# A change to a kernel

A Trainium2 kernel in raw Bass. Each change is traced through the code before it is run; then its result is given, and at the end why.

## The inputs

From the reference program:

~~~python
kernel_name = 'mk_gnn_resnorm_d2_gnn_r32_5162a4'
~~~

The reference program's inputs, by name, type and shape:

~~~text
x: float32 [50000, 128]
src: int32 [25000]
dst: int32 [25000]
edge_attr_128: float32 [25000, 128]
L0_gnn_Wl0: float32 [128, 128]
L0_gnn_bl0: float32 [128]
L0_gnn_Wr0: float32 [128, 128]
L0_gnn_Wl1: float32 [128, 128]
L0_gnn_bl1: float32 [128]
L0_gnn_Wr1: float32 [128, 128]
L0_gnn_Wl2: float32 [128, 128]
L0_gnn_bl2: float32 [128]
L0_gnn_Wr2: float32 [128, 128]
L1_gnn_Wq: float32 [128, 128]
L1_gnn_Wk: float32 [128, 128]
L1_gnn_Wv: float32 [128, 128]
L1_gnn_Wek: float32 [128, 128]
L1_gnn_Wev: float32 [128, 128]
L1_gnn_W_exp: float32 [8, 8]
L1_gnn_W_out: float32 [128, 128]
~~~

## The kernel

This version passes the check below. Parts that the changes do not touch are left out, as marked.

~~~python
from contextlib import ExitStack
import concourse.bass as bass
from concourse import mybir
F32 = mybir.dt.float32
I32 = mybir.dt.int32
BF16 = mybir.dt.bfloat16
ALU = mybir.AluOpType
ACT = mybir.ActivationFunctionType
P = 128
TPC = 4
CH = P * TPC
U = 8
LINE = 256
SORT = P * LINE
LOGN = SORT.bit_length() - 1
EPS = 1e-5
RESET = -1e38
FAR = float(1 << 20)
class At:
    def __init__(self, phase, j, u, last=False, per=U):
        self.phase, self.j, self.u, self.last, self.per = phase, j, u, last, per
    def index(self):
        return self.j * self.per + self.u
    def slot(self, n):
        return self.u % n
    def use(self, n):
        return self.j * (self.per // n) + self.u // n
    def before(self):
        return At(self.phase, self.j, self.u - 1)
    def later(self, phase, chunks):
        return At(phase, self.j, self.u + chunks, self.last)
    def item(self, n, i):
        return At(self.phase, self.j, self.u * n + i, self.last and i == n - 1, self.per * n)
    def chunk(self, n):
        return At(self.phase, self.j, self.u // n, self.last, self.per // n)
class Signal:
    def __init__(self, semaphore, name, buffers, by, phases, credit=None):
        self.n = buffers if by % 16 == 0 else 1
        self.sems = [semaphore(f"{name}{i}") for i in range(self.n)]
        self.buffers, self.by, self.phases = buffers, by, phases
        self.credit = (1 if self.n > 1 else 3 * U) if credit is None else credit
    def _had(self, phase, slot, whole):
        had = 0
        for name, chunks in self.phases:
            if name == phase and not whole:
                break
            had += -(-(chunks - slot) // self.n)
            if name == phase:
                break
        return had
    def of(self, c):
        return self.sems[c.slot(self.n)]
    def after(self, c, ago=0):
        assert ago % self.n == 0
        return (c.use(self.n) + (self._had(c.phase, c.slot(self.n), False) + 1 - ago // self.n + self.credit)) * self.by
    def free(self, c):
        return self.after(c, self.buffers)
    def earlier(self, eng, c, chunks):
        for slot in range(self.n):
            had = self._had(c.phase, slot, False) + -(-(chunks - 1 - slot) // self.n)
            eng.wait_ge(self.sems[slot], (had + self.credit) * self.by)
    def end(self, eng, phase):
        for slot in range(self.n):
            eng.wait_ge(self.sems[slot], (self._had(phase, slot, True) + self.credit) * self.by)
def run(eng, phase, stages, count, to_end=True):
    lead = max(n for n, _ in stages)
    whole = (count - 1 - lead) // U
    def single(s):
        for n, f in stages:
            if 0 <= s + n < count:
                f(At(phase, (s + n) // U, (s + n) % U, to_end and s + n == count - 1))
    for s in range(-lead, 0):
        single(s)
    with eng.Fori(0, whole) as j:
        for u in range(U):
            for n, f in stages:
                f(At(phase, j, u + n))
    for s in range(whole * U, count):
        single(s)
def take(ap, start, n):
    return ap[start:start + n] if isinstance(start, int) else ap[bass.ds(start, n)]
def take_cols(ap, start, n):
    return ap[:, start:start + n] if isinstance(start, int) else ap[:, bass.ds(start, n)]
def by_tile(ap):
    return ap.rearrange("p (t d) -> p t d", t=TPC)
def gnn_kernel(nc, x, src, dst, ea, Wl0, bl0, Wr0, Wl1, bl1, Wr1, Wl2, bl2, Wr2,
               Wq, Wk, Wv, Wek, Wev, Wexp, Wout, out):
    N, D = x.shape
    E = src.shape[0]
    H = Wexp.shape[0]
    HD = D // H
    NC = -(-E // CH)
    NN = -(-N // CH)
    FIRST = NN - NC
    EP = NC * CH
    XW = D + 4
    HALF = N // 2
    MAG0, SRC0 = 128, 512
    assert D == P and N <= 50432 and E < 1 << 15 and EP <= SORT and NN == 2 * NC
    def dram(name, shape, dt=F32):
        return nc.dram_tensor(name, shape, dt, kind="Internal").ap()
    xe = dram("x_with_lookup", (N, XW))
# ... lines 103 to 109 left out
    with ExitStack() as ctx:
        def sb(name, shape, dt=F32):
            return ctx.enter_context(nc.sbuf_tensor(name, shape, dt))
        def sem(name):
            return ctx.enter_context(nc.semaphore(name))
        bank = [ctx.enter_context(nc.psum_tensor(f"bank{i}", [P, CH], F32)) for i in range(8)]
# ... lines 116 to 132 left out
        def part(shape, dt=F32):
            n = 1
            for k in shape:
                n *= k
            ap = hsrc[:, carved[0]:carved[0] + n]
            carved[0] += n
            names = " ".join("abcd"[:len(shape)])
            if len(shape) > 1:
                ap = ap.rearrange(f"p ({names}) -> p {names}", **dict(zip("abcd", shape[:-1])))
            return ap if dt == F32 else ap.bitcast(dt)
# ... lines 143 to 146 left out
        V = [part([2, LINE]) for _ in range(2)]
# ... lines 148 to 156 left out
        col_f = sb("col_f", [P, 2, LINE])
        col_i = sb("col_i", [P, 6, LINE], I32)
        lookup = sb("lookup", [P, LINE], I32)
        XB = part([4, TPC, XW])
        dsti = sb("dsti", [P, 4, TPC], I32)
        XN = sb("XN", [P, U, TPC, D])
        EB = XN[:, :, :, :].rearrange("p s t d -> p (s t d)")[:, 0:4 * TPC * XW].rearrange("p (s t d) -> p s t d", s=4, t=TPC)
        GX = sb("GX", [P, U, TPC, XW])
        idx_a = sb("idx_a", [P, U, TPC], I32)
        idx_b = sb("idx_b", [P, U, TPC], I32)
        idx_c = sb("idx_c", [P, U, TPC], I32)
        idx_d = sb("idx_d", [P, U, TPC], I32)
        lval = sb("lval", [P, U, TPC])
# ... lines 170 to 181 left out
        PL = part([U, 3, TPC, D])
        carved[0] = 0
        GP = part([U, TPC, D])
        GD = part([U, TPC, D])
# ... lines 186 to 199 left out
        W_FILES = [Wl0, Wr0, Wl1, Wr1, Wl2, Wr2, Wv, Wout, Wq, Wk, Wek, Wev]
        T_L, T_R, T_V, T_VO, T_NOUT = (0, 2, 4), (1, 3, 5), 6, 7, 8
        V_SRC_A, V_DST_A, V_PUT_A, V_ID_B, V_SRC_B, V_PUT_B, V_POS, V_INV = range(8)
# ... lines 203 to 226 left out
        def signal(name, buffers, by, phases, credit=None):
            signals.append(Signal(sem, name, buffers, by, phases, credit))
            return signals[-1]
        XE, EA, LK = [("xe", NN)], [("mean1", NC)], [("lk", NC)]
# ... lines 231 to 233 left out
        MEANS = [(f"mean{i}", NC) for i in range(3)]
        CHAIN = [("dense", NN), ("dst", NC)]
        NODES = [("dense", NN), ("attend", NN)]
        NORM = [("dense", NN), ("dst", NC), ("attend", 3 * NC)]
        DST, ATT, REST = [("dst", NC)], [("attend", NC)], [("rest", NC)]
        ATT2, ATT3 = [("attend", 2 * NC)], [("attend", 3 * NC)]
        POOLED = [("lk", NC), *MEANS, ("dst", NC)]
        idx_ready = signal("idx_ready", U, 1, POOLED + ATT)
        put_ready = signal("put_ready", U, 1, DST + REST)
        gathered = signal("gathered", U, 64, MEANS + DST + ATT, 0)
        m_turned = signal("m_turned", 2, 1, MEANS)
# ... lines 245 to 253 left out
        t_done, t_kept = signal("t_done", 2, 1, CHAIN), signal("t_kept", 2, 1, CHAIN)
# ... lines 255 to 285 left out
        def norm_slot(c):
            return c.slot(3 if c.phase == "attend" else 2)
        def normed_by(c):
            if c.phase != "attend":
                return n_done, c, 2
            if c.u % 3 == 1:
                return n_done, c.chunk(3), 1
            return n_node, c.chunk(3).item(2, c.u % 3 // 2), 2
        def wait_normed(eng, c):
            sig, what, _ = normed_by(c)
            eng.wait_ge(sig.of(what), sig.after(what))
        def wait_norm_slot(eng, c):
            sig, what, ago = normed_by(c)
            eng.wait_ge(sig.of(what), sig.after(what, ago))
        def hold(eng, name):
            eng.sem_inc(held[name], 1)
        def file_rows(table, rows, c):
            return take(table, rows - CH if c.last else c.index() * CH, CH).rearrange("(q t) d -> q t d", t=TPC)
        def sorted_rows(table, c):
            return take(table, c.index() * CH, CH).rearrange("(t q) d -> q t d", q=P)
        def on_all(row, c):
            return take(row, c.index() * CH, CH).rearrange("(a n) -> a n", a=1).to_broadcast([P, CH])
        def second(f):
            return lambda c: f(c.later("dense", FIRST))
# ... lines 310 to 321 left out
        def _(sp):
# ... lines 323 to 356 left out
            def x_load(c):
                sp.wait_ge(added.of(c), added.after(c, U))
                sp.dma_start(XN[:, c.slot(U), :, :], file_rows(x, N, c)).then_inc(x_in.of(c), 16)
            def x_store(c):
                if c.last:
                    x_out.earlier(sp, c, NN)
                sp.wait_ge(n_done.of(c), n_done.after(c))
                sp.dma_start(file_rows(xp, N, c), normed[:, c.slot(4), :, :]).then_inc(x_out.of(c), 16)
            run(sp, "dense", [(7, x_load), (0, x_store)], FIRST, to_end=False)
            def flag_load(c):
                sig = m_seg if c.phase != "attend" else a_step1
                sp.wait_ge(sig.of(c), sig.after(c, 4))
                sp.dma_start(flag[:, c.slot(4), :], on_all(reset_row if c.phase == "attend" else same_row, c)).then_inc(flag_in.of(c), 16)
            def prod_store(c):
                sp.wait_ge(m_scaled.of(c), m_scaled.after(c))
                hold(sp, "sp")
                sp.dma_start(sorted_rows(prod_table[int(c.phase[-1])], c), prod[:, c.slot(4), :, :]).then_inc(m_stored.of(c), 16)
            def ea_load(c):
                s = c.slot(4)
                sp.wait_ge(ea_out.of(c), ea_out.free(c))
                hold(sp, "sp")
                sp.dma_start(EB[:, s, :, 0:D], file_rows(ea, E, c)).then_inc(ea_in.of(c), 16)
                sp.dma_start(dsti[:, s, :], take(dst, E - CH if c.last else c.index() * CH, CH).rearrange("(q t) -> q t", t=TPC)).then_inc(ea_in.of(c), 16)
            def ea_store(c):
                if c.last:
                    ea_out.earlier(sp, c, NC)
                sp.wait_ge(ea_in.of(c), ea_in.after(c))
                hold(sp, "sp")
                sp.wait_ge(ea_dst.of(c), ea_dst.after(c))
                hold(sp, "sp")
                sp.dma_start(file_rows(eae, E, c), EB[:, c.slot(4), :, :]).then_inc(ea_out.of(c), 16)
# ... lines 388 to 392 left out
            def pl_load(c):
                sp.wait_ge(u2_done.of(c), u2_done.after(c, U))
                hold(sp, "sp")
                sp.wait_ge(added.of(c), added.after(c, U))
                hold(sp, "sp")
                for i in range(3):
                    sp.dma_start(PL[:, c.slot(U), i, :, :], sorted_rows(prod_table[i], c)).then_inc(pl_in.of(c), 16)
            run(sp, "dst", [(0, pl_load)], NC)
            put_done.end(sp, "dst")
            def node_load(half):
                def f(c):
                    node, item = c.item(2, half), c.item(3, 2 * half)
                    sp.wait_ge(added.of(item), added.after(item, 3 * U // 2))
                    sp.dma_start(XN[:, node.slot(U), :, :], file_rows(xp, N, node)).then_inc(x_in.of(node), 16)
                return f
            def att_store(i):
                def f(c):
                    item = c.item(3, i)
                    if item.last:
                        x_out.earlier(sp, item, 3 * NC)
                    wait_normed(sp, item)
                    to = sorted_rows(attended, c) if i == 1 else file_rows(out, N, c.item(2, i // 2))
                    sp.dma_start(to, normed[:, item.slot(4), :, :]).then_inc(x_out.of(item), 16)
                return f
            ea_out.end(sp, "mean1")
            run(sp, "attend", [(3, flag_load), (2, node_load(0)), (2, node_load(1)), (0, att_store(0)),
                               (0, att_store(1)), (0, att_store(2))], NC)
            x_out.end(sp, "attend")
            def rest_load(c):
                sp.wait_ge(put_free.of(c), put_free.after(c, U))
                hold(sp, "sp")
                sp.dma_start(XN[:, c.slot(U), :, :], sorted_rows(attended, c)).then_inc(x_in.of(c), 16)
            run(sp, "rest", [(0, rest_load)], NC)
            put_done.end(sp, "rest")
            sp.sem_inc(all_out, 1)
        @block.gpsimd
        def _(pool):
# ... lines 430 to 432 left out
            pool.affine_select(out=ident[:, :], in_=ident[:, :], compare_op=ALU.not_equal, fill=1.0, base=0,
                               pattern=[[-1, P]], channel_multiplier=1).then_inc(pool_const, 1)
            pool.iota(pos[:, :], pattern=[[1, LINE]], base=0, channel_multiplier=LINE).then_inc(pool_const, 1)
            for s in range(4):
                pool.memset(XB[:, s, :, D:XW], float(EP)).then_inc(pool_const, 1)
            pool.wait_ge(pool_const, 7)
            def stage(ap, signal_, buf):
                def f(c):
                    pool.tensor_copy(buf[:, c.slot(U), :], take_cols(ap, c.index() * TPC, TPC)).then_inc(signal_.of(c), 1)
                return f
            def gather(buf, table, idx, width, c, sig):
                for t in range(TPC):
                    pool.indirect_dma_start(buf[:, c.slot(U), t, 0:width], None, table,
                                            bass.IndirectOffsetOnAxis(ap=idx[:, c.slot(U), t:t + 1], axis=0)).then_inc(sig.of(c), 16)
            pool.wait_ge(cols_ready, 1)
            pool.wait_ge(rows_out, 32)
            xe_out.end(pool, "xe")
            def lk_stage(c):
                pool.tensor_copy(lval[:, c.slot(4), :], take_cols(col_f[:, 0, :], c.index() * TPC, TPC))
                pool.tensor_copy(idx_a[:, c.slot(4), :], take_cols(col_i[:, V_PUT_A, :], c.index() * TPC, TPC)).then_inc(idx_ready.of(c), 1)
            def lk_put(c):
                pool.wait_ge(idx_ready.of(c), idx_ready.after(c))
                hold(pool, "pool")
                for t in range(TPC):
                    pool.indirect_dma_start(xe, bass.IndirectOffsetOnAxis(ap=idx_a[:, c.slot(4), t:t + 1], axis=0),
                                            lval[:, c.slot(4), t:t + 1], None, element_offset=D,
                                            bounds_check=N - 1, oob_is_err=False).then_inc(put_done.of(c), 16)
            def lk_settle(c):
                pool.wait_ge(put_done.of(c), put_done.after(c))
                hold(pool, "pool")
            run(pool, "lk", [(0, lk_settle), (3, lk_stage), (2, lk_put)], NC)
            put_done.end(pool, "lk")
            def mean_stage(c):
                pool.wait_ge(m_turned.of(c), m_turned.after(c, U))
                cols = col_i[:, V_SRC_A, :] if c.phase == "mean0" else lookup[:, :]
                pool.tensor_copy(idx_a[:, c.slot(U), :], take_cols(cols, c.index() * TPC, TPC)).then_inc(idx_ready.of(c), 1)
            def mean_gather(c):
                pool.wait_ge(idx_ready.of(c), idx_ready.after(c))
                pool.wait_ge(m_turned.of(c), m_turned.after(c, U))
                if c.phase == "mean0":
                    pool.wait_ge(m_look.of(c), m_look.free(c))
                hold(pool, "pool")
                if c.phase == "mean0":
                    gather(GX, xe, idx_a, XW, c, gathered)
                else:
                    gather(GX, prod_table[int(c.phase[-1]) - 1], idx_a, D, c, gathered)
            for i in range(3):
                if i:
                    m_look.end(pool, "mean0")
                    m_stored.end(pool, f"mean{i - 1}")
                    pool.wait_ge(zero_out, 16 * 6)
                run(pool, f"mean{i}", [(1, mean_stage), (0, mean_gather)], NC)
            def dst_stage(c):
                pool.wait_ge(t_done.of(c), t_done.after(c, U))
                hold(pool, "pool")
                pool.tensor_copy(idx_a[:, c.slot(U), :], take_cols(col_i[:, V_DST_A, :], c.index() * TPC, TPC)).then_inc(idx_ready.of(c), 1)
            def dst_gather(c):
                pool.wait_ge(idx_ready.of(c), idx_ready.after(c))
                pool.wait_ge(added.of(c), added.after(c, U))
                hold(pool, "pool")
                gather(GX, x, idx_a, D, c, gathered)
            def put_stage(c):
                cols = col_i[:, V_PUT_A if c.phase == "dst" else V_PUT_B, :]
                pool.tensor_copy(idx_b[:, c.slot(U), :], take_cols(cols, c.index() * TPC, TPC)).then_inc(put_ready.of(c), 1)
            def put(c):
                pool.wait_ge(put_ready.of(c), put_ready.after(c))
                if c.phase == "dst":
                    pool.wait_ge(n_done.of(c), n_done.after(c))
                    table, rows = xp, normed[:, c.slot(4), :, :]
                else:
                    pool.wait_ge(x_in.of(c), x_in.after(c))
                    table, rows = out, XN[:, c.slot(U), :, :]
                hold(pool, "pool")
                for t in range(TPC):
                    pool.indirect_dma_start(table,
                                            bass.IndirectOffsetOnAxis(ap=idx_b[:, c.slot(U), t:t + 1], axis=0),
                                            rows[:, t, :], None,
                                            bounds_check=N - 1, oob_is_err=False).then_inc(put_done.of(c), 16)
            def settle(c):
                pool.wait_ge(put_done.of(c), put_done.after(c))
                hold(pool, "pool")
                pool.sem_inc(put_free.of(c), 1)
            m_turned.end(pool, "mean2")
            x_out.end(pool, "dense")
            run(pool, "dst", [(8, dst_stage), (7, dst_gather), (2, put_stage), (1, put), (0, settle)], NC)
            put_done.end(pool, "dst")
            ea_out.end(pool, "mean1")
            def rows_used(c):
                item = c.item(3, 2)
                pool.wait_ge(a_turned.of(item), a_turned.after(item, 3 * U))
            def att_stage(c):
                rows_used(c)
                hold(pool, "pool")
                pool.tensor_copy(idx_c[:, c.slot(U), :], take_cols(col_i[:, V_SRC_B, :], c.index() * TPC, TPC))
                pool.tensor_copy(idx_a[:, c.slot(U), :], take_cols(col_i[:, V_ID_B, :], c.index() * TPC, TPC)).then_inc(idx_ready.of(c), 1)
            def att_gather(c):
                item = c.item(3, 1)
                pool.wait_ge(idx_ready.of(c), idx_ready.after(c))
                rows_used(c)
                pool.wait_ge(dst_idx.of(c), dst_idx.free(c))
                pool.wait_ge(added.of(item), added.after(item, 3 * U))
                hold(pool, "pool")
                gather(GX, eae, idx_a, XW, c, ea_got)
                gather(GP, xp, idx_c, D, c, gathered)
            def att_dst(c):
                pool.wait_ge(ea_got.of(c), ea_got.after(c))
                rows_used(c)
                hold(pool, "pool")
                pool.tensor_copy(idx_d[:, c.slot(U), :], GX[:, c.slot(U), :, D:D + 1].rearrange("p t a -> p (t a)")).then_inc(dst_idx.of(c), 1)
                pool.wait_ge(dst_idx.of(c), dst_idx.after(c))
                hold(pool, "pool")
                gather(GD, xp, idx_d, D, c, dst_got)
            run(pool, "attend", [(9, att_stage), (8, att_gather), (6, att_dst)], NC)
            x_out.end(pool, "attend")
            run(pool, "rest", [(3, put_stage), (2, put), (0, settle)], NC)
            put_done.end(pool, "rest")
        @block.tensor
        def _(pe):
            def turn_in(dst, src):
                return pe.transpose(dst, src, ident[0:src.shape[0], 0:src.shape[0]])
            pe.wait_ge(pool_const, 7)
            pe.wait_ge(w_loaded, 16 * len(W_FILES))
# ... lines 555 to 581 left out
            def rows_turned(rows, c):
                pe.wait_ge(t_kept.of(c), t_kept.after(c, 1))
                for t in range(TPC):
                    last = turn_in(bank[0][:, t * P:(t + 1) * P], rows[:, c.slot(U), t, 0:D])
                last.then_inc(t_done.of(c), 1)
            def chain_t(c):
                if c.phase == "dst":
                    pe.wait_ge(gathered.of(c), gathered.after(c))
                    rows_turned(GX, c)
                else:
                    pe.wait_ge(x_in.of(c), x_in.after(c))
                    rows_turned(XN, c)
            def layer(i, c, psum, before, kept_before, done, kept):
                pe.wait_ge(kept_before.of(c), kept_before.after(c))
                pe.wait_ge(kept.of(c), kept.after(c, 1))
                dst_phase = c.phase == "dst"
                last = pe.matmul(psum[:, :], wt[:, T_R[i], :], before[:, c.slot(2), :], start=True, stop=not dst_phase)
                if dst_phase:
                    pe.wait_ge(pl_in.of(c), pl_in.after(c))
                    for t in range(TPC):
                        last = pe.matmul(psum[:, t * P:(t + 1) * P], PL[:, c.slot(U), i, t, :], ident[:, :],
                                         start=False, stop=t == TPC - 1)
                last.then_inc(done.of(c), 1)
            def chain_1(c):
                layer(0, c, bank[1], h0, t_kept, u1_done, u1_kept)
            def chain_2(c):
                layer(1, c, bank[2], h1, u1_kept, u2_done, u2_kept)
            def chain_y(c):
                pe.wait_ge(u2_kept.of(c), u2_kept.after(c))
                pe.wait_ge(added.of(c), added.free(c))
                y = bank[6 + c.slot(2)]
                pe.matmul(y[:, :], ones3[:, :], b2row[:, :, :].rearrange("k t d -> k (t d)"), start=True, stop=False)
                for t in range(TPC):
                    last = pe.matmul(y[:, t * P:(t + 1) * P], h2[:, c.slot(2), t * P:(t + 1) * P], wt[:, T_R[2], :],
                                     start=False, stop=t == TPC - 1)
                last.then_inc(y_done.of(c), 1)
            chain = [(3, chain_t), (2, chain_1), (1, chain_2), (0, chain_y)]
            run(pe, "dense", chain, FIRST, to_end=False)
            def mean_turn(c):
# ... lines 621 to 626 left out
                else:
                    i = int(c.phase[-1]) - 1
                    pe.matmul(psum[:, :], wt[:, T_R[i], :], take_cols(hsrc, c.index() * CH, CH), start=True, stop=False)
                    for t in range(TPC):
                        last = pe.matmul(psum[:, t * P:(t + 1) * P], GX[:, c.slot(U), t, 0:D], ident[:, :],
                                         start=False, stop=t == TPC - 1)
                last.then_inc(m_turned.of(c), 1)
            def mean_prod(c):
                pe.wait_ge(m_seg.of(c), m_seg.after(c))
                pe.wait_ge(m_scaled.of(c), m_scaled.free(c))
                for t in range(TPC):
                    last = pe.matmul(bank[3 + c.slot(2)][:, t * P:(t + 1) * P], seg[:, c.slot(2), t * P:(t + 1) * P],
                                     wt[:, T_L[int(c.phase[-1])], :], start=True, stop=True)
                last.then_inc(m_prod.of(c), 1)
# ... lines 641 to 650 left out
            def att_turn(i):
                rows, sig = ((GX, ea_got), (GP, gathered), (GD, dst_got))[i]
                def f(c):
                    item = c.item(3, i)
                    pe.wait_ge(sig.of(c), sig.after(c))
                    pe.wait_ge(a_kept.of(item), a_kept.free(item))
                    for t in range(TPC):
                        last = turn_in(bank[0][:, t * P:(t + 1) * P], rows[:, c.slot(U), t, 0:D])
                    last.then_inc(a_turned.of(item), 1)
                return f
            def node_turn(half):
                def f(c):
                    node = c.item(2, half)
                    pe.wait_ge(x_in.of(node), x_in.after(node))
                    pe.wait_ge(f_kept.of(node), f_kept.free(node))
                    for t in range(TPC):
                        last = turn_in(bank[1][:, t * P:(t + 1) * P], XN[:, node.slot(U), t, :])
                    last.then_inc(f_turned.of(node), 1)
                return f
            def att_qkv(c):
                s, kept = c.slot(2), c.item(3, 2)
                pe.wait_ge(a_kept.of(kept), a_kept.after(kept))
                pe.wait_ge(a_qk.of(c), a_qk.free(c))
                pe.matmul(bank[2][:, :], wraw[:, W_Q, :], src_t[:, c.slot(4), :], start=True, stop=True)
                pe.matmul(bank[3][:, :], wraw[:, W_K, :], h2[:, s, :], start=True, stop=False)
                pe.matmul(bank[3][:, :], wraw[:, W_EK, :], h0[:, s, :], start=False, stop=True).then_inc(a_qk_psum.of(c), 1)
                pe.wait_ge(a_v.of(c), a_v.free(c))
                pe.matmul(bank[4][:, :], wraw[:, W_V, :], h2[:, s, :], start=True, stop=False)
                pe.matmul(bank[4][:, :], wraw[:, W_EV, :], h0[:, s, :], start=False, stop=True).then_inc(a_v_psum.of(c), 1)
            def att_logit(c):
                pe.wait_ge(a_qk.of(c), a_qk.after(c))
                pe.wait_ge(a_dmax.of(c), a_dmax.free(c))
                pe.matmul(bank[5][:, :], wexp_rep[:, :, :].rearrange("p h d -> p (h d)"), qk[:, :],
                          start=True, stop=True).then_inc(a_logit.of(c), 1)
            def att_y(c):
                item = c.item(3, 1)
                y = bank[6 + item.slot(2)]
                pe.wait_ge(a_agg.of(c), a_agg.after(c))
                pe.wait_ge(added.of(item), added.free(item))
                for t in range(TPC):
                    pe.matmul(y[:, t * P:(t + 1) * P], src_t[:, c.slot(4), t * P:(t + 1) * P], wt[:, T_VO, :], start=True, stop=False)
                    last = pe.matmul(y[:, t * P:(t + 1) * P], agg[:, c.slot(2), t * P:(t + 1) * P], wt[:, T_NOUT, :],
                                     start=False, stop=True)
                last.then_inc(y_done.of(item), 1)
            def node_y(half):
                def f(c):
                    item, node = c.item(3, 2 * half), c.item(2, half)
                    pe.wait_ge(f_kept.of(node), f_kept.after(node))
                    pe.wait_ge(added.of(item), added.free(item))
                    for t in range(TPC):
                        last = pe.matmul(bank[6 + item.slot(2)][:, t * P:(t + 1) * P],
                                         node_t[:, node.slot(4), t * P:(t + 1) * P], wt[:, T_VO, :], start=True, stop=True)
                    last.then_inc(y_done.of(item), 1)
                return f
# ... lines 705 to 707 left out
        def _(act):
# ... lines 709 to 711 left out
            def xe_load(c):
                act.wait_ge(xe_out.of(c), xe_out.free(c))
                act.dma_start(XB[:, c.slot(4), :, 0:D], file_rows(x, N, c)).then_inc(xe_in.of(c), 16)
            def xe_store(c):
                if c.last:
                    xe_out.earlier(act, c, NN)
                act.wait_ge(xe_in.of(c), xe_in.after(c))
                act.dma_start(file_rows(xe, N, c), XB[:, c.slot(4), :, :]).then_inc(xe_out.of(c), 16)
            run(act, "xe", [(2, xe_load), (0, xe_store)], NN)
            act.wait_ge(cols_ready, 1)
            def keep_t(c):
                act.wait_ge(t_done.of(c), t_done.after(c))
                act.wait_ge(u1_done.of(c), u1_done.free(c))
                act.activation(h0[:, c.slot(2), :], bank[0][:, :], ACT.Copy).then_inc(t_kept.of(c), 1)
            def keep_1(c):
                act.wait_ge(u1_done.of(c), u1_done.after(c))
                act.wait_ge(u2_done.of(c), u2_done.free(c))
                act.activation(h1[:, c.slot(2), :], bank[1][:, :], ACT.Relu, bias=bcol[:, 0:1]).then_inc(u1_kept.of(c), 1)
            def keep_2(c):
                act.wait_ge(u2_done.of(c), u2_done.after(c))
                act.wait_ge(y_done.of(c), y_done.free(c))
                act.activation(h2[:, c.slot(2), :], bank[2][:, :], ACT.Relu, bias=bcol[:, 1:2]).then_inc(u2_kept.of(c), 1)
            def inverse_root(c):
                s = norm_slot(c)
                act.wait_ge(n_aggr.of(c), n_aggr.after(c))
                act.activation(logv[:, s, :], mv[:, s, :, 1], ACT.Ln, bias=eps[:, 0:1]).then_inc(n_log.of(c), 1)
                act.wait_ge(n_log.of(c), n_log.after(c))
                wait_norm_slot(act, c)
                act.activation(rstd[:, s, :], logv[:, s, :], ACT.Exp, scale=-0.5).then_inc(n_rstd.of(c), 1)
            chain = [(3, keep_t), (2, keep_1), (1, keep_2), (0, inverse_root)]
            run(act, "dense", chain, FIRST, to_end=False)
            def ea_fill(c):
                s = c.slot(4)
                act.wait_ge(ea_in.of(c), ea_in.after(c))
                act.activation(EB[:, s, :, D:XW], dsti[:, s, :].rearrange("p (t a) -> p t a", a=1).to_broadcast([P, TPC, XW - D]),
                               ACT.Copy).then_inc(ea_dst.of(c), 1)
            def mean_keep(c):
                act.wait_ge(m_turned.of(c), m_turned.after(c))
                i = int(c.phase[-1])
                h = take_cols(hsrc, c.index() * CH, CH)
                if i == 0:
                    act.activation(h, bank[5][:, :], ACT.Copy).then_inc(m_h.of(c), 1)
                else:
                    act.activation(h, bank[5][:, :], ACT.Relu, bias=bcol[:, i - 1:i]).then_inc(m_h.of(c), 1)
# ... lines 756 to 765 left out
            def att_keep(i):
                def f(c):
                    item, y = c.item(3, i), c.item(3, 1)
                    act.wait_ge(a_turned.of(item), a_turned.after(item))
                    if i == 1:
                        act.wait_ge(y_done.of(y), y_done.after(y, 12))
                        to = src_t[:, c.slot(4), :]
                    else:
                        act.wait_ge(a_v_psum.of(c), a_v_psum.after(c, 2))
                        to = (h2 if i else h0)[:, c.slot(2), :]
                    act.activation(to, bank[0][:, :], ACT.Copy).then_inc(a_kept.of(item), 1)
                return f
            def node_keep(half):
                def f(c):
                    item, node = c.item(3, 2 * half), c.item(2, half)
                    act.wait_ge(f_turned.of(node), f_turned.after(node))
                    act.wait_ge(y_done.of(item), y_done.after(item, 6))
                    act.activation(node_t[:, node.slot(4), :], bank[1][:, :], ACT.Copy).then_inc(f_kept.of(node), 1)
                return f
            def att_k(c):
                act.wait_ge(a_qk_psum.of(c), a_qk_psum.after(c))
                act.wait_ge(a_qk.of(c), a_qk.free(c))
                act.activation(k_sb[:, :], bank[3][:, :], ACT.Copy).then_inc(a_k.of(c), 1)
            def att_v(c):
                act.wait_ge(a_v_psum.of(c), a_v_psum.after(c))
                act.wait_ge(a_wv.of(c), a_wv.after(c, 2))
                act.activation(v_sb[:, c.slot(2), :], bank[4][:, :], ACT.Copy).then_inc(a_v.of(c), 1)
            def att_exp(c):
                act.wait_ge(a_dmax.of(c), a_dmax.after(c))
                act.wait_ge(a_num.of(c), a_num.after(c, 1))
                act.activation(decay[:, :], dmax[:, 0, :], ACT.Exp)
                act.activation(weight[:, :], dmax[:, 1, :], ACT.Exp).then_inc(a_exp.of(c), 1)
            def att_reciprocal(c):
                act.wait_ge(a_den.of(c), a_den.after(c))
                act.wait_ge(a_agg.of(c), a_agg.after(c, 1))
                act.activation(qr[:, :], den[:, c.slot(2), :], ACT.Ln).then_inc(a_rlog.of(c), 1)
                act.wait_ge(a_rlog.of(c), a_rlog.after(c))
                act.activation(qr[:, :], qr[:, :], ACT.Exp, scale=-1.0).then_inc(a_rden.of(c), 1)
            def root(i):
                return lambda c: inverse_root(c.item(3, i))
            def node_norm(half):
                def f(c):
                    item, node = c.item(3, 2 * half), c.item(2, half)
                    s = norm_slot(item)
                    act.wait_ge(n_shift.of(node), n_shift.after(node))
                    act.wait_ge(x_out.of(item), x_out.free(item))
                    for t in range(TPC):
                        last = act.activation(normed[:, item.slot(4), t, :], res[:, s, t, :], ACT.Identity,
                                              bias=shift[:, s, t:t + 1], scale=rstd[:, s, t:t + 1])
                    last.then_inc(n_node.of(node), 1)
                return f
            run(act, "attend", [(0, root(0)), (0, root(1)), (2, att_k), (0, root(2)), (0, node_norm(0)),
                                (3, att_keep(0)), (1, node_keep(0)), (3, att_keep(1)), (1, att_exp), (1, node_keep(1)),
                                (3, att_keep(2)), (1, att_reciprocal), (2, att_v), (0, node_norm(1))], NC)
        @block.vector
        def _(dve):
            done = [0]
            def link(ins):
                done[0] += 1
                ins.then_inc(dve_step, 1)
                dve.wait_ge(dve_step, done[0])
            dve.memset(kin[:, :, :], N).then_inc(pad_ready, 1)
            dve.memset(zrow[:, :], 0.0).then_inc(pad_ready, 1)
            link(dve.memset(ones[:, :], 1.0))
            link(dve.memset(ones3[:, :], 1.0))
            link(dve.memset(eps[:, :], EPS))
            link(dve.memset(carry_row[:, :, :], 0.0))
            link(dve.memset(seg[:, :, :], 0.0))
            w = [one[:, :] for one in work]
            a_bits, b_bits = V[0][:, 0, :].bitcast(I32), V[0][:, 1, :].bitcast(I32)
            dve.wait_ge(pool_const, 7)
            dve.wait_ge(keys_loaded, 64)
            dst_k, src_k = kin[:, 0, :], kin[:, 1, :]
            link(dve.tensor_scalar(w[0], dst_k, float(HALF), None, ALU.is_lt))
            link(dve.tensor_scalar(w[1], dst_k, -float(HALF), None, ALU.add))
# ... lines 841 to 860 left out
            for what, n in plan:
# ... lines 862 to 884 left out
                dve.wait_ge(sort_step, 2 * steps + 2)
                dve.tensor_tensor(to[:, :, 0, :], pairs[:, :, 0, :], upper, ALU.min).then_inc(sort_step, 1)
                dve.tensor_tensor(to[:, :, 1, :], pairs[:, :, 0, :], upper, ALU.max).then_inc(sort_step, 1)
                steps += 1
                now = flat[side]
# ... lines 890 to 949 left out
            for i in range(8):
                dve.wait_ge(value_turned, i + 1)
                to = col_i[:, i, :] if i < 6 else col_f[:, i - 6, :]
                link(dve.tensor_copy(to.rearrange("q (p a) -> q a p", a=2), bank[i][:, 0:LINE].rearrange("q (a p) -> q a p", a=2)))
            dve.memset(work[5][:, 0:1], 0.0).then_inc(cols_ready, 1)
            def add(rows, c):
# ... lines 956 to 958 left out
                wait_norm_slot(dve, c)
                if c.phase == "dst":
                    dve.tensor_tensor(res[:, s, :, :], y, rows, ALU.add).then_inc(added0.of(c), 1)
                    dve.wait_ge(added0.of(c), added0.after(c))
                    dve.wait_ge(pl_in.of(c), pl_in.after(c))
                    dve.tensor_tensor(res[:, s, :, :], res[:, s, :, :], PL[:, c.slot(U), 2, :, :], ALU.add).then_inc(added.of(c), 1)
                else:
                    dve.tensor_tensor(res[:, s, :, :], y, rows, ALU.add).then_inc(added.of(c), 1)
                dve.wait_ge(added.of(c), added.after(c))
# ... lines 968 to 975 left out
            def norm(c):
                s, (sig, what, _) = norm_slot(c), normed_by(c)
                dve.wait_ge(n_rstd.of(c), n_rstd.after(c))
                if c.phase == "dst":
                    dve.wait_ge(put_free.of(c), put_free.free(c))
                else:
                    dve.wait_ge(x_out.of(c), x_out.free(c))
                for t in range(TPC):
                    last = dve.tensor_scalar(normed[:, c.slot(4), t, :], res[:, s, t, :], mv[:, s, t, 0:1],
                                             rstd[:, s, t:t + 1], ALU.subtract, ALU.mult)
                last.then_inc(sig.of(what), 1)
            def add_x(c):
                add(XN[:, c.slot(U), :, :], c)
            def add_gathered(c):
                add(GX[:, c.slot(U), :, 0:D], c)
            run(dve, "dense", [(1, add_x), (0, norm)], FIRST, to_end=False)
            def mean_seg(c):
                dve.wait_ge(m_h.of(c), m_h.after(c))
                dve.wait_ge(flag_in.of(c), flag_in.after(c))
                dve.wait_ge(m_prod.of(c), m_prod.free(c))
                before = c.before()
                dve.wait_ge(m_seg.of(before), m_seg.after(before))
                dve.tensor_tensor_scan(seg[:, c.slot(2), :], flag[:, c.slot(4), :], take_cols(hsrc, c.index() * CH, CH),
                                       seg[:, before.slot(2), CH - 1:CH], ALU.mult, ALU.add).then_inc(m_seg.of(c), 1)
                if c.phase == "mean0":
                    dve.wait_ge(gathered.of(c), gathered.after(c))
                    dve.tensor_copy(take_cols(lookup, c.index() * TPC, TPC), GX[:, c.slot(U), :, D:D + 1].rearrange("p t a -> p (t a)"))\
                       .then_inc(m_look.of(c), 1)
            def mean_scale(c):
                dve.wait_ge(m_prod.of(c), m_prod.after(c))
                dve.wait_ge(m_stored.of(c), m_stored.free(c))
                inv = take_cols(col_f[:, 1, :], c.index() * TPC, TPC).rearrange("p (t a) -> p t a", a=1).to_broadcast([P, TPC, D])
                dve.tensor_tensor(prod[:, c.slot(4), :, :], by_tile(bank[3 + c.slot(2)][:, :]), inv, ALU.mult)\
                   .then_inc(m_scaled.of(c), 1)
            for i in range(3):
                if i == 0:
                    run(dve, "mean0", [(3, mean_seg), (1, mean_scale), (1, second(add_x)), (0, second(norm))], NC)
                else:
                    run(dve, f"mean{i}", [(1, mean_seg), (0, mean_scale)], NC)
            x_out.end(dve, "dense")
            run(dve, "dst", [(1, add_gathered), (0, norm)], NC)
            put_done.end(dve, "dst")
            for sums in (runmax, den, num):
                link(dve.memset(sums[:, :, :], 0.0))
            def att_qk(c):
                dve.wait_ge(a_k.of(c), a_k.after(c))
                dve.wait_ge(a_logit.of(c), a_logit.free(c))
                dve.tensor_tensor(qk[:, :], bank[2][:, :], k_sb[:, :], ALU.mult).then_inc(a_qk.of(c), 1)
            def att_max(c):
                s, before = c.slot(2), c.before()
                top, prev = runmax[:, s, 1:CH + 1], runmax[:, s, 0:CH]
                reset, logit = flag[:, c.slot(4), :], bank[5][:, :]
                dve.wait_ge(a_max.of(before), a_max.after(before))
                dve.tensor_copy(runmax[:, s, 0:1], runmax[:, before.slot(2), CH:CH + 1]).then_inc(a_carry.of(c), 1)
                dve.wait_ge(a_carry.of(c), a_carry.after(c))
                dve.wait_ge(flag_in.of(c), flag_in.after(c))
                dve.wait_ge(a_logit.of(c), a_logit.after(c))
                dve.tensor_tensor_scan(top, reset, logit, runmax[:, s, 0:1], ALU.add, ALU.max).then_inc(a_max.of(c), 1)
                dve.wait_ge(a_exp.of(c), a_exp.free(c))
                dve.wait_ge(a_max.of(c), a_max.after(c))
                dve.tensor_tensor(dmax[:, 0, :], prev, reset, ALU.add).then_inc(a_step1.of(c), 1)
                dve.tensor_tensor(dmax[:, 1, :], logit, top, ALU.subtract)
                dve.wait_ge(a_step1.of(c), a_step1.after(c))
                dve.tensor_tensor(dmax[:, 0, :], dmax[:, 0, :], top, ALU.subtract).then_inc(a_dmax.of(c), 1)
            def att_sums(c):
                s, before = c.slot(2), c.before()
                dve.wait_ge(a_exp.of(c), a_exp.after(c))
                dve.wait_ge(a_den.of(before), a_den.after(before))
                dve.tensor_tensor_scan(den[:, s, :], decay[:, :], weight[:, :], den[:, before.slot(2), CH - 1:CH],
                                       ALU.mult, ALU.add).then_inc(a_den.of(c), 1)
                dve.wait_ge(a_v.of(c), a_v.after(c))
                dve.tensor_tensor(weight[:, :], weight[:, :], v_sb[:, s, :], ALU.mult).then_inc(a_wv.of(c), 1)
                dve.wait_ge(a_wv.of(c), a_wv.after(c))
                dve.wait_ge(a_num.of(before), a_num.after(before))
                dve.tensor_tensor_scan(num[:, s, :], decay[:, :], weight[:, :], num[:, before.slot(2), CH - 1:CH],
                                       ALU.mult, ALU.add).then_inc(a_num.of(c), 1)
                item = c.item(3, 1)
                dve.wait_ge(a_rden.of(c), a_rden.after(c))
                dve.wait_ge(a_num.of(c), a_num.after(c))
                dve.wait_ge(y_done.of(item), y_done.after(item, 6))
                dve.tensor_tensor(agg[:, s, :], num[:, s, :], qr[:, :], ALU.mult).then_inc(a_agg.of(c), 1)
            def att_add(i):
                def f(c):
                    rows = GP[:, c.slot(U), :, :] if i == 1 else XN[:, c.item(2, i // 2).slot(U), :, :]
                    add(rows, c.item(3, i))
                return f
            def att_norm(c):
                norm(c.item(3, 1))
            def node_shift(half):
                def f(c):
                    item, node = c.item(3, 2 * half), c.item(2, half)
                    s = norm_slot(item)
                    dve.wait_ge(n_rstd.of(item), n_rstd.after(item))
                    dve.scalar_tensor_tensor(shift[:, s, :], mv[:, s, :, 0], -1.0, rstd[:, s, :], ALU.mult, ALU.mult)\
                       .then_inc(n_shift.of(node), 1)
                return f
            run(dve, "attend", [(0, att_add(0)), (0, att_add(1)), (0, node_shift(0)), (0, att_add(2)), (0, att_norm),
                                (0, node_shift(1)), (1, att_max), (2, att_qk), (1, att_sums)], NC)
_INS = ["x", "src", "dst", "edge_attr_128", "L0_gnn_Wl0", "L0_gnn_bl0", "L0_gnn_Wr0", "L0_gnn_Wl1", "L0_gnn_bl1",
        "L0_gnn_Wr1", "L0_gnn_Wl2", "L0_gnn_bl2", "L0_gnn_Wr2", "L1_gnn_Wq", "L1_gnn_Wk", "L1_gnn_Wv", "L1_gnn_Wek",
        "L1_gnn_Wev", "L1_gnn_W_exp", "L1_gnn_W_out"]
def kernel(**inputs):
# ... lines 1078 to 1083 left out
    for name in _INS:
        a = _np.ascontiguousarray(inputs[name])
        arrays[f"in_{name}_dram"] = a
        args.append(nc.dram_tensor(f"in_{name}_dram", a.shape, _mybir.dt.from_np(a.dtype), kind="ExternalInput").ap())
    x = arrays["in_x_dram"]
    args.append(nc.dram_tensor("out_0_dram", x.shape, _mybir.dt.from_np(x.dtype), kind="ExternalOutput").ap())
# ... lines 1090 to 1093 left out
~~~

## The check

Each version is built for the chip and then run in the instruction-level simulator with its race detector on. The run must end, and the outputs must be finite and agree with the reference within bounds. A version can fail by a data race, a semaphore race, a deadlock, NaN or inf, wrong values, a read of memory that it has not written, or a refusal by the build. The simulator fills memory that was never written with NaN and refuses most reads of bytes that still belong to an earlier tile. The race detector takes semaphore waits and drains, with what follows from them, as order. Queue order serves between TensorE's matmuls and transposes, except in the row-tile case below; on another engine it does not order a compute instruction's write after an earlier compute instruction's read, whatever the distance. It also counts as data races, when nothing orders them, two engines on one PSUM bank and 32-partition quadrant, reads included; two matmuls from different row tiles of one tiling mode into one bank and quadrant; and two Pool instructions in which different Q7 cores both read or both write the same 16 partitions, the cores being counted from each operand's start partition. A wait on an engine's compute instruction covers its earlier compute instructions. Most reads of SBUF or PSUM bytes last written under another tensor's name are refused, padding included.

## Change 1, to the kernel above

~~~diff
--- before.py
+++ after.py
@@ -10,6 +10,7 @@
 TPC = 4
 CH = P * TPC
 U = 8
+BLOCK = 4
 LINE = 256
 SORT = P * LINE
 LOGN = SORT.bit_length() - 1
@@ -25,8 +26,8 @@
         return self.u % n
     def use(self, n):
         return self.j * (self.per // n) + self.u // n
-    def before(self):
-        return At(self.phase, self.j, self.u - 1)
+    def ahead(self, k):
+        return At(self.phase, self.j, self.u + k, per=self.per)
     def later(self, phase, chunks):
         return At(phase, self.j, self.u + chunks, self.last)
     def item(self, n, i):
@@ -436,10 +437,14 @@
             for s in range(4):
                 pool.memset(XB[:, s, :, D:XW], float(EP)).then_inc(pool_const, 1)
             pool.wait_ge(pool_const, 7)
-            def stage(ap, signal_, buf):
-                def f(c):
-                    pool.tensor_copy(buf[:, c.slot(U), :], take_cols(ap, c.index() * TPC, TPC)).then_inc(signal_.of(c), 1)
-                return f
+            def stage(c, signal_, *copies):
+                first, count = c.slot(U), BLOCK if not isinstance(c.j, int) else min(BLOCK, NC - c.index())
+                for to, cols in copies:
+                    last = pool.tensor_copy(to[:, first:first + BLOCK, :].rearrange("p c t -> p (c t)"),
+                                            take_cols(cols, c.index() * TPC, BLOCK * TPC))
+                last.then_inc(signal_.of(c), count)
+            def block_of(f):
+                return lambda c: f(c) if c.u % BLOCK == 0 else None
             def gather(buf, table, idx, width, c, sig):
                 for t in range(TPC):
                     pool.indirect_dma_start(buf[:, c.slot(U), t, 0:width], None, table,
@@ -448,24 +453,23 @@
             pool.wait_ge(rows_out, 32)
             xe_out.end(pool, "xe")
             def lk_stage(c):
-                pool.tensor_copy(lval[:, c.slot(4), :], take_cols(col_f[:, 0, :], c.index() * TPC, TPC))
-                pool.tensor_copy(idx_a[:, c.slot(4), :], take_cols(col_i[:, V_PUT_A, :], c.index() * TPC, TPC)).then_inc(idx_ready.of(c), 1)
+                stage(c, idx_ready, (lval, col_f[:, 0, :]), (idx_a, col_i[:, V_PUT_A, :]))
             def lk_put(c):
                 pool.wait_ge(idx_ready.of(c), idx_ready.after(c))
                 hold(pool, "pool")
                 for t in range(TPC):
-                    pool.indirect_dma_start(xe, bass.IndirectOffsetOnAxis(ap=idx_a[:, c.slot(4), t:t + 1], axis=0),
-                                            lval[:, c.slot(4), t:t + 1], None, element_offset=D,
+                    pool.indirect_dma_start(xe, bass.IndirectOffsetOnAxis(ap=idx_a[:, c.slot(U), t:t + 1], axis=0),
+                                            lval[:, c.slot(U), t:t + 1], None, element_offset=D,
                                             bounds_check=N - 1, oob_is_err=False).then_inc(put_done.of(c), 16)
             def lk_settle(c):
                 pool.wait_ge(put_done.of(c), put_done.after(c))
                 hold(pool, "pool")
-            run(pool, "lk", [(0, lk_settle), (3, lk_stage), (2, lk_put)], NC)
+            run(pool, "lk", [(0, lk_settle), (4, block_of(lk_stage)), (3, lk_put)], NC)
             put_done.end(pool, "lk")
             def mean_stage(c):
-                pool.wait_ge(m_turned.of(c), m_turned.after(c, U))
-                cols = col_i[:, V_SRC_A, :] if c.phase == "mean0" else lookup[:, :]
-                pool.tensor_copy(idx_a[:, c.slot(U), :], take_cols(cols, c.index() * TPC, TPC)).then_inc(idx_ready.of(c), 1)
+                end = c.ahead(BLOCK - 1)
+                pool.wait_ge(m_turned.of(end), m_turned.after(end, U))
+                stage(c, idx_ready, (idx_a, col_i[:, V_SRC_A, :] if c.phase == "mean0" else lookup[:, :]))
             def mean_gather(c):
                 pool.wait_ge(idx_ready.of(c), idx_ready.after(c))
                 pool.wait_ge(m_turned.of(c), m_turned.after(c, U))
@@ -481,19 +485,19 @@
                     m_look.end(pool, "mean0")
                     m_stored.end(pool, f"mean{i - 1}")
                     pool.wait_ge(zero_out, 16 * 6)
-                run(pool, f"mean{i}", [(1, mean_stage), (0, mean_gather)], NC)
+                run(pool, f"mean{i}", [(1, block_of(mean_stage)), (0, mean_gather)], NC)
             def dst_stage(c):
-                pool.wait_ge(t_done.of(c), t_done.after(c, U))
+                end = c.ahead(BLOCK - 1)
+                pool.wait_ge(t_done.of(end), t_done.after(end, U))
                 hold(pool, "pool")
-                pool.tensor_copy(idx_a[:, c.slot(U), :], take_cols(col_i[:, V_DST_A, :], c.index() * TPC, TPC)).then_inc(idx_ready.of(c), 1)
+                stage(c, idx_ready, (idx_a, col_i[:, V_DST_A, :]))
             def dst_gather(c):
                 pool.wait_ge(idx_ready.of(c), idx_ready.after(c))
                 pool.wait_ge(added.of(c), added.after(c, U))
                 hold(pool, "pool")
                 gather(GX, x, idx_a, D, c, gathered)
             def put_stage(c):
-                cols = col_i[:, V_PUT_A if c.phase == "dst" else V_PUT_B, :]
-                pool.tensor_copy(idx_b[:, c.slot(U), :], take_cols(cols, c.index() * TPC, TPC)).then_inc(put_ready.of(c), 1)
+                stage(c, put_ready, (idx_b, col_i[:, V_PUT_A if c.phase == "dst" else V_PUT_B, :]))
             def put(c):
                 pool.wait_ge(put_ready.of(c), put_ready.after(c))
                 if c.phase == "dst":
@@ -514,17 +518,16 @@
                 pool.sem_inc(put_free.of(c), 1)
             m_turned.end(pool, "mean2")
             x_out.end(pool, "dense")
-            run(pool, "dst", [(8, dst_stage), (7, dst_gather), (2, put_stage), (1, put), (0, settle)], NC)
+            run(pool, "dst", [(8, block_of(dst_stage)), (7, dst_gather), (2, block_of(put_stage)), (1, put), (0, settle)], NC)
             put_done.end(pool, "dst")
             ea_out.end(pool, "mean1")
             def rows_used(c):
                 item = c.item(3, 2)
                 pool.wait_ge(a_turned.of(item), a_turned.after(item, 3 * U))
             def att_stage(c):
-                rows_used(c)
+                rows_used(c.ahead(BLOCK - 1))
                 hold(pool, "pool")
-                pool.tensor_copy(idx_c[:, c.slot(U), :], take_cols(col_i[:, V_SRC_B, :], c.index() * TPC, TPC))
-                pool.tensor_copy(idx_a[:, c.slot(U), :], take_cols(col_i[:, V_ID_B, :], c.index() * TPC, TPC)).then_inc(idx_ready.of(c), 1)
+                stage(c, idx_ready, (idx_c, col_i[:, V_SRC_B, :]), (idx_a, col_i[:, V_ID_B, :]))
             def att_gather(c):
                 item = c.item(3, 1)
                 pool.wait_ge(idx_ready.of(c), idx_ready.after(c))
@@ -542,9 +545,9 @@
                 pool.wait_ge(dst_idx.of(c), dst_idx.after(c))
                 hold(pool, "pool")
                 gather(GD, xp, idx_d, D, c, dst_got)
-            run(pool, "attend", [(9, att_stage), (8, att_gather), (6, att_dst)], NC)
+            run(pool, "attend", [(9, block_of(att_stage)), (8, att_gather), (6, att_dst)], NC)
             x_out.end(pool, "attend")
-            run(pool, "rest", [(3, put_stage), (2, put), (0, settle)], NC)
+            run(pool, "rest", [(4, block_of(put_stage)), (3, put), (0, settle)], NC)
             put_done.end(pool, "rest")
         @block.tensor
         def _(pe):
@@ -831,6 +834,7 @@
             link(dve.memset(eps[:, :], EPS))
             link(dve.memset(carry_row[:, :, :], 0.0))
             link(dve.memset(seg[:, :, :], 0.0))
+            link(dve.memset(lookup[:, :], 0))
             w = [one[:, :] for one in work]
             a_bits, b_bits = V[0][:, 0, :].bitcast(I32), V[0][:, 1, :].bitcast(I32)
             dve.wait_ge(pool_const, 7)
@@ -993,7 +997,7 @@
                 dve.wait_ge(m_h.of(c), m_h.after(c))
                 dve.wait_ge(flag_in.of(c), flag_in.after(c))
                 dve.wait_ge(m_prod.of(c), m_prod.free(c))
-                before = c.before()
+                before = c.ahead(-1)
                 dve.wait_ge(m_seg.of(before), m_seg.after(before))
                 dve.tensor_tensor_scan(seg[:, c.slot(2), :], flag[:, c.slot(4), :], take_cols(hsrc, c.index() * CH, CH),
                                        seg[:, before.slot(2), CH - 1:CH], ALU.mult, ALU.add).then_inc(m_seg.of(c), 1)
@@ -1022,7 +1026,7 @@
                 dve.wait_ge(a_logit.of(c), a_logit.free(c))
                 dve.tensor_tensor(qk[:, :], bank[2][:, :], k_sb[:, :], ALU.mult).then_inc(a_qk.of(c), 1)
             def att_max(c):
-                s, before = c.slot(2), c.before()
+                s, before = c.slot(2), c.ahead(-1)
                 top, prev = runmax[:, s, 1:CH + 1], runmax[:, s, 0:CH]
                 reset, logit = flag[:, c.slot(4), :], bank[5][:, :]
                 dve.wait_ge(a_max.of(before), a_max.after(before))
@@ -1038,7 +1042,7 @@
                 dve.wait_ge(a_step1.of(c), a_step1.after(c))
                 dve.tensor_tensor(dmax[:, 0, :], dmax[:, 0, :], top, ALU.subtract).then_inc(a_dmax.of(c), 1)
             def att_sums(c):
-                s, before = c.slot(2), c.before()
+                s, before = c.slot(2), c.ahead(-1)
                 dve.wait_ge(a_exp.of(c), a_exp.after(c))
                 dve.wait_ge(a_den.of(before), a_den.after(before))
                 dve.tensor_tensor_scan(den[:, s, :], decay[:, :], weight[:, :], den[:, before.slot(2), CH - 1:CH],
~~~

### Trace

1. Hunks in order.
- `BLOCK = 4` added.
- `before()` becomes `ahead(k)`, which keeps `per`.
- `stage` copies four chunks' indices into slots `first..first+3` and increments by `count`; `block_of` fires when `c.u % 4 == 0`.
- `lk_stage`/`lk_put`: `lval`, `idx_a` on `slot(U)`; leads 4 and 3; `idx_ready`, `put_done`.
- `mean_stage`: waits on `m_turned` for `end = c+3`; `idx_a`, `lookup`.
- `dst_stage`: `t_done` for `end`; `idx_a`.
- `put_stage`: `idx_b`, `put_ready`.
- dst run: both stages blocked, leads unchanged (8, 7, 2, 1, 0).
- `att_stage`: `rows_used(c+3)`; `idx_c`, `idx_a`.
- rest run: leads 4, 3, 0.
- `link(dve.memset(lookup, 0))`.
- three `c.before()` become `c.ahead(-1)`.

2. Counts. `idx_ready` and `put_ready` have `by = 1`, so one semaphore each, credit 24, and `after(c) = index + had + 1 + 24`. Do the block increments sum to NC per phase? Inside `Fori`, `j` is a register and `count = 4`. The largest staged index there is `whole*8 - 1 + n <= count - 2 - lead + n <= NC - 2`, which does not prove that the block ends inside NC. `NN == 2*NC`, `E < 32768` and `N <= 50432` give NC <= 49. With N = 50000 and E = 25000, NC = 49, NN = 98. Taking NC = 49: lk, lead 4, `whole = 44//8 = 5`, staged in the loop 4..40, singles 0 and 44 (count 4 each) and 48 (count 1). Sum: 12*4 + 1 = 49. mean, lead 1: `whole = 47//8 = 5`, loop stages 4..40, singles 0, 44, 48. dst, lead 8: `whole = 40//8 = 5`, dst_stage indices 8..47 in the loop, last block 44..47, single 48 with count 1. attend, lead 9: `whole = 39//8 = 4`, loop up to 40. rest, lead 4: as lk. All sum to 49.

3. Bounds. The last block reads columns 48*4 = 192 to 207 of a 256-column `LINE`, and writes slots 0..3 of 8. `first` is 0 or 4, so `first + 4 <= 8`. `col_i` and `col_f` are written over all `LINE` columns before `cols_ready`. `lookup` was written only up to column 195; the new memset covers 196..207. Its `link` precedes the `cols_ready` increment on VectorE, and Pool waits `pool.wait_ge(cols_ready, 1)`. The `link` wait on `dve_step` also orders it before the later `tensor_copy` into `lookup`. The I32 memset in SBUF on VectorE is the same form as `dve.memset(kin, N)` and touches no PSUM.

4. lk phase. Step s runs settle(s), stage(s+4), put(s+3). Does stage(c) overwrite slots still read by scatters? Block c..c+3 reuses the slots of chunks c-8..c-5. At s = c-4, `lk_settle` has waited `put_done.after` for every chunk up to c-4. For c = 8: s = 4, settled 0..4, overwritten 0..3. `put(3)` at s = 0 needs `idx_ready` 28; stage(0) at s = -4 brought it to 28. The declaration of `put_done` is left out. Puts now run 3 ahead of settle; at put(s+3), chunks s+1..s+3 are in flight, three distinct semaphores if it has 4 or more buffers. `put_free.free(c)` guarding `normed[:, c.slot(4)]` points to 4 for `put_free`; the buffer count of `put_done` is not shown.

5. mean phases. Step s runs stage(s+1), gather(s). stage(c) waits for `m_turned` of chunk c+3-8 = c-5. Gathers up to c-2 were issued earlier, so TensorE can turn c-5 without Pool advancing, provided its own lines wait on nothing later; `mean_turn` is partly left out and so is its run. In mean0 TensorE interleaves `second(...)` dense stages, whose own waits are on no Pool signal. At the start of mean1 and mean2, stage(0) waits for index -5 of the phase, that is the previous phase's chunk NC-5 = 44. It overwrites slots 0..3, which the previous phase's chunk 48 (slot 0) read. For i >= 1, `m_look.end` and `m_stored.end(pool, mean{i-1})` come first and follow from all gathers. For mean0, `put_done.end(pool, "lk")` covers it. The short last block (48) also writes slots 1..3, last read by chunks 41..43; the wait is for chunk 46, which covers them, and gather 46 was issued at s = 46 before stage(48) at s = 47.

6. dst phase, `dst_stage`. Step s runs dst_stage(s+8), dst_gather(s+7), put_stage(s+2), put(s+1), settle(s). dst_stage(c) at s = c-8 waits for `t_done` of chunk c-5 = s+3. Gathers up to s+6 are issued. Can TensorE reach `chain_t(s+3)`? With chain leads (3,2,1,0), chain_t(s+3) is first in TensorE step s; before it come chain_y(s-1), needing `added` of s-3, and the ACT keeps. VectorE step k runs add(k+1), norm(k); add(s-3) needs norm(s-5), which needs `put_free` of s-9, settled. ACT keep_t(s+2) follows inverse_root(s-2), needing add(s-2), y_done(s-2), `wait_norm_slot` on norm(s-4), `put_free` s-8. All settled by Pool before step s. `pl_load` depends on `u2_done` and `added` eight back. No cycle.

7. dst phase, `put_stage`. It has no wait of its own and relies on `settle`. put_stage(c) runs at s = c-2, after settle(c-3). It overwrites slots of c-8..c-5, settled. For c = 8: s = 6, settled 0..5, overwritten 0..3. put(c+3) needs `put_ready` at index c+4+24, given by the +4. `idx_b` is safe.

8. attend phase. Step s runs att_stage(s+9), att_gather(s+8), att_dst(s+6). `rows_used(c.ahead(3))` forms item index 3(c+3)+2, ago 24, so it waits for `a_turned` item 2 of chunk c-5 = s+4, the `GD` turn. That turn needs `dst_got` of chunk s+4, issued by att_dst at Pool step s-2. Already issued: the latest att_dst is s+5. TensorE's run for attend is left out; ACT's `att_keep` leads are 3, and nothing printed in the attend stages of TensorE, ACT, VectorE or SP waits on Pool beyond `ea_got`, `gathered`, `dst_got` of the chunk turned. Turns come in chunk order, so chunk s+4 needs only chunks <= s+4. For c = 48 at s = 39: waits chunk 43, att_dst(43) at s = 37. `after` uses `use(1) = j*24 + u`, and `ahead` keeps `per = 8` before `item` scales it. The turn of item 2 follows items 0 and 1 on TensorE, which waited on both gathers reading `idx_a` and `idx_c`.

9. rest phase. Step s runs put_stage(s+4), put(s+3), settle(s). put_stage(c) at s = c-4 comes after settle(c-5), exactly the last overwritten chunk. For c = 8: s = 4, settled 0..3, overwritten 0..3. put(s+3) is issued before settle(s), so s..s+3 are in flight: four chunks, distinct semaphores at 4 buffers; chunk s+3 reuses the semaphore of s-1, settled. put(c) needs `x_in`, whose `rest_load` waits `put_free` of c-8, settled long before.

10. Pool neighbours. The two copies in `stage` write different tensors on the same 128 partitions from partition 0, so each core keeps its own 16. The increment on the last covers the first. `ahead(-1)` on chunk-level `c` has `per = U`, equal to `before()`.

11. Semaphore waits. A wait at 25..28 is met only by the single +4 increment, all from one engine in order.

12. No fault found on the printed lines. The riskiest new access is the rest-phase `put_stage` write to `idx_b`, closed with no margin by `settle(c-5)` in the previous step; the read past NC in `lookup` is closed by the new memset. The forecast is a pass, with residual risk in the unprinted `put_done` declaration.

Verdict before the run: it passes the check (chance of passing: 80 in 100).

### Result

The version passed the check.

## Why change 1 passed

A near version read memory that it had not written, or went out of bounds:

~~~text
RuntimeError: Attempt to read data for sbuf tensor lookup (id: 26) accessed memory that's partially uninitialized
~~~

From that version to this one:

~~~diff
--- before.py
+++ after.py
@@ -835,4 +835,5 @@
             link(dve.memset(carry_row[:, :, :], 0.0))
             link(dve.memset(seg[:, :, :], 0.0))
+            link(dve.memset(lookup[:, :], 0))
             w = [one[:, :] for one in work]
             a_bits, b_bits = V[0][:, 0, :].bitcast(I32), V[0][:, 1, :].bitcast(I32)
~~~

`stage` always copies a whole block, `take_cols(cols, c.index() * TPC, BLOCK * TPC)`; only `count` is cut to `NC - c.index()`. In mean1 and mean2 the source is `lookup`, which `mean_seg` fills in mean0 with TPC columns for each of NC chunks. When NC is not a multiple of 4, the last block reads past them. At NC = 49 block 48 reads columns 192 to 207, and mean0 wrote 0 to 195.

`link(dve.memset(lookup[:, :], 0))` writes all 256 columns first. It precedes the `cols_ready` increment, which Pool waits for. The near version lacks only that line, and its message reports `lookup` as partially uninitialized. It names the tensor, not the reader, which is likely that last copy in mean1. The kernel before the change copied TPC columns per chunk and stayed inside what mean0 wrote.

The rule, no read of unwritten memory, comes from the check and the message. By the code, no gather uses the surplus indices, so a chip would likely ignore them (not run).

Within a phase, slot reuse holds through the waits on `c.ahead(BLOCK - 1)`, which cover chunk c-5, the last reader of the four slots, and through the earlier `lk_settle` and `settle` in lk, dst and rest.

The trace in hindsight. Step 3 decided it by closing the read past NC with the new memset. Step 5 is false at "the wait is for chunk 46": `end` is 51, less `U` gives chunk 43, which still covers readers 40 to 43. Steps 2, 3, 5 and 8 use NC = 49, which `E` = 25000 and `CH` = 512 give; the near version's message by itself supports only that NC is not a multiple of 4. Steps 4 and 9 rested on the left-out `put_done` declaration. Steps 5, 6 and 8 rested on left-out TensorE or ACT runs and buffer counts. The pass settles those doubts, and the increment sums, for these inputs in the simulator.

To carry over. When per-chunk copies are merged into fixed-size blocks, work out the columns that the last block reads and find who writes each of them before that read, since trimming the semaphore count does not trim the copy.
